# A change to a kernel

A Trainium2 kernel in raw Bass. Each change is traced through the code before it is run; then its result is given, and at the end why.

## The inputs

From the reference program:

~~~python
kernel_name = 'mk_adj_resnorm_d4_adj_r2_ae16e1'
~~~

The reference program's inputs, by name, type and shape:

~~~text
x: float32 [16, 512, 128]
adj: float32 [512, 512]
L0_gnn_alpha_train: float32 [512]
L0_gnn_w: float32 [128, 128]
L0_gnn_d: float32 [128]
L0_gnn_fc_in_w: float32 [128, 128]
L0_gnn_fc_in_b: float32 [128]
L1_gnn_W1: float32 [256, 128]
L1_gnn_b1: float32 [256]
L1_gnn_g1: float32 [256]
L1_gnn_be1: float32 [256]
L1_gnn_W2: float32 [128, 256]
L1_gnn_b2: float32 [128]
L1_gnn_g2: float32 [128]
L1_gnn_be2: float32 [128]
L2_gnn_W: float32 [128, 384]
L3_gnn_W: float32 [128, 128]
L3_gnn_a: float32 [256, 1]
~~~

## The kernel

This version passes the check below. Parts that the changes do not touch are left out, as marked.

~~~python
from contextlib import ExitStack
from math import factorial
import concourse.bass as bass
from concourse import mybir
F32 = mybir.dt.float32
F32R = mybir.dt.float32r
BF16 = mybir.dt.bfloat16
ALU = mybir.AluOpType
ACT = mybir.ActivationFunctionType
AX = mybir.AxisListType
P = 128
B, N, D = 16, 512, 128
NT = N // P
STEPS = 8
DT = 1.0 / STEPS
BABY = 3
H, HD = 4, D // 4
CH = 256 // P
EPS = 1e-5
MASKED = -1.0e30
CREDIT = 2
SLOPE = 0.2
def after(b, per, k=None):
    return (b + CREDIT) * per + (per if k is None else k)
def hold(eng, gate):
    eng.sem_inc(gate, 1)
def flat(ap):
    return ap.rearrange("p a b -> p (a b)")
# ... lines 29 to 34 left out
def setup_constants(nc, ctx, m, ins, bank):
    def sb(name, shape, dt=F32):
        return ctx.enter_context(nc.sbuf_tensor(name, shape, dt))
    m.X = sb("X", [P, B, NT, D])
    m.ident = sb("ident", [P, P])
    m.identb = sb("identb", [P, P], BF16)
    m.neg_half = sb("neg_half", [P, 16])
    m.mask_ij = sb("mask_ij", [P, NT, N], BF16)
    m.mask_ji = sb("mask_ji", [P, NT, N], BF16)
# ... lines 44 to 60 left out
def batch_flat(X, b):
    return X[:, bass.ds(b, 1)].rearrange("p a t d -> p (a t d)")
class Norm:
    def __init__(self, nc, ctx, m, name):
        self.m = m
        self.stats = [ctx.enter_context(nc.sbuf_tensor(f"{name}_stats{k}", [P, 4, 6], F32)) for k in range(2)]
# ... lines 67 to 70 left out
        self.gate = ctx.enter_context(nc.semaphore(f"{name}_gate"))
        self.s_stats, self.s_aggr, self.s_eps, self.s_rstd, self.s_x = (
            ctx.enter_context(nc.semaphore(f"{name}_{x}")) for x in ("stats", "aggr", "eps", "rstd", "x"))
# ... lines 74 to 122 left out
def layer0(nc, m, ins, bank, L1):
    GB = 2
    groups = B // GB
    with ExitStack() as own:
        def sb(name, shape, dt=F32):
            return own.enter_context(nc.sbuf_tensor(name, shape, dt))
        sems = []
        def sem(name):
            sems.append(nc.alloc_semaphore("l0_" + name))
            return sems[-1]
# ... lines 133 to 141 left out
        G = [sb(f"G{k}", [P, BABY, NT, GB * D]) for k in range(2)]
# ... lines 143 to 168 left out
        junk = in_G("junk", [P, N])
# ... lines 170 to 175 left out
        col = sb("col", [P, 5, NT])
        coef = sb("coef", [P, 9])
        Y = sb("Y", [P, 2, NT])
# ... lines 179 to 209 left out
        gate = sem("gate")
        x_st = [sem(f"x_staged{k}") for k in range(GB)]
        x_hi = sem("x_high")
        x_lo = sem("x_low")
# ... lines 214 to 265 left out
        def _(sp):
# ... lines 267 to 305 left out
        def _(act):
# ... lines 307 to 332 left out
            def step(s, par, alive, nth):
                for what, k in order_of(s, "ACT"):
# ... lines 335 to 387 left out
                    elif what == "#v":
                        act.wait_ge(wa_c, 3)
                        for n, f in enumerate((1.0, 1.0 / (1.0 - SLOPE))):
                            act.activation(m.wB[n][:], m.WX[:, D + n:D + n + 1].broadcast_to([P, P]), ACT.Copy,
                                           scale=f).then_inc(wb_c, 1)
# ... lines 393 to 423 left out
        def _(pool):
# ... lines 425 to 468 left out
        def _(dve):
# ... lines 470 to 514 left out
            def step(s, par, alive, nth):
                for what, k in order_of(s, "DVE"):
# ... lines 517 to 595 left out
                    elif what == "#Y":
                        dve.wait_ge(t_Yr, 1)
                        for t in range(NT):
                            dve.wait_ge(v_Y2, t)
                            dve.tensor_tensor_reduce(out=dY[:].rearrange("p t d -> p (t d)"), in0=psum_y[2][:], in1=L[:, t],
                                                     scale=1.0, scalar=0.0, op0=ALU.mult, op1=ALU.add,
# ... lines 602 to 638 left out
                    elif what == "#w":
# ... lines 640 to 647 left out
                        dve.tensor_copy(L1.W3T[:], bank[3][:, 0:D]).then_inc(wt_c, 1)
                    elif what == "#v":
                        dve.wait_ge(wa_ps, 1)
                        for n, (col, f) in enumerate(((0, 1.0), (1, 1.0 - SLOPE), (1, SLOPE))):
                            dve.tensor_scalar(m.WX[:, D + n:D + n + 1], bank[3][:, col:col + 1], f, None, ALU.mult).then_inc(wa_c, 1)
                    elif what == "#D":
                        dve.wait_ge(t_AT, NT)
                        dve.wait_ge(v_mij, 1)
                        for t in range(NT):
                            s_ = slice(t * P, t * P + P)
                            dve.tensor_tensor(A[:, t, s_], A[:, t, s_], m.ident[:], ALU.add).then_inc(v_As, 1)
# ... lines 659 to 682 left out
        def _(pe):
# ... lines 684 to 700 left out
            pe.transpose(bank[7][:, 0:D], w_sb[:], m.ident[:]).then_inc(t_wT, 1)
# ... lines 702 to 706 left out
            def step(s, par, alive, nth):
                for what, k in order_of(s, "PE"):
                    if what in STAGE and not alive[STAGE[what]]:
                        continue
                    if what == "y":
# ... lines 712 to 718 left out
                        else:
                            pe.wait_ge(x_lo, after(b, 1))
# ... lines 721 to 755 left out
                    elif what == "#R":
                        n = RV_FIRST[k - 1]
                        pe.wait_ge(v_R, 9 - n)
                        pe.matmul(bank[7][:, 0:(8 - n) * D], RV[:, n], flat(RV[:, n:8]), start=True, stop=True).then_inc(t_R, 1)
                    elif what == "#Q":
                        pe.wait_ge(v_R, 9)
                        pe.wait_ge(fc_in, 16)
                        for n, (rv, out) in enumerate(Q_BANKS):
                            pe.matmul(out, fc[:], flat(rv), start=True, stop=True).then_inc(t_Q, 1)
                    elif what == "#C":
                        pe.wait_ge(c_bB, 1)
                        for n, (rv, out) in enumerate(C_BANKS):
                            pe.wait_ge(c_Q, n + 1)
                            pe.matmul(out, bB[:], flat(rv), start=True, stop=True).then_inc(t_cB, 1)
# ... lines 770 to 788 left out
                    elif what == "#w":
                        pe.wait_ge(la_w_in, 2 * 16)
                        pe.wait_ge(g_sb, after(B - 1, NT))
                        for n, w in enumerate((L1.w1, L1.w2)):
                            for c in range(CH):
                                pe.transpose(bank[4][:, (n * CH + c) * P:(n * CH + c + 1) * P], w[:, c],
                                             m.ident[:]).then_inc(la_w_ps, 1)
                        pe.wait_ge(w3_in, 2 * 16)
                        pe.transpose(bank[3][:, 0:D], m.WX[:, 0:D], m.ident[:]).then_inc(wt_ps, 1)
                    elif what == "#v":
                        pe.wait_ge(wt_c, 1)
                        pe.matmul(bank[3][:, 0:2], L1.W3T[:], L1.a3[:], start=True, stop=True).then_inc(wa_ps, 1)
# ... lines 801 to 834 left out
class Layer1:
    def __init__(self, nc, m):
        self.first = nc.sbuf_base
        self.at = nc.sbuf_base
        def at(name, shape, dt=F32):
# ... lines 840 to 849 left out
        self.st1 = at("st1", [P, CH, B, 6])
        self.st2 = at("st2", [P, 1, B, 6])
# ... lines 852 to 856 left out
        self.w1 = at("w1", [P, CH, D])
# ... lines 858 to 861 left out
        self.at = 170304
# ... lines 863 to 865 left out
        self.at = 221952
# ... lines 867 to 872 left out
def layer1_rest(nc, ctx, m, bank, L1):
    with ExitStack() as own:
        own.enter_context(nc.sbuf_tensor("layer1_kept", [P, (L1.kept - L1.first) // 4], F32))
# ... lines 876 to 878 left out
def batch_norm_affine(nc, m, name, st, par, aff, channels):
    with ExitStack() as own:
# ... lines 881 to 888 left out
        def _(dve):
# ... lines 890 to 898 left out
        def _(pool):
            pool.wait_ge(agg, channels)
            pool.tensor_scalar(ve[:], mv[:, :, 1], EPS, 1.0, ALU.add, ALU.mult).then_inc(root, 1)
            pool.wait_ge(root, 1)
            pool.tensor_tensor(ve[:], ve[:], m.neg_half[:, 0:channels], ALU.pow).then_inc(root, 1)
def layer1_second(nc, m, bank, W2T, par2, Hb, aff1, O, st2):
    with ExitStack() as own:
        hf = [own.enter_context(nc.sbuf_tensor(f"hf{k}", [P, CH, N], F32)) for k in range(2)]
        relu = own.enter_context(nc.semaphore("relu"))
        o_ps, o_sb, o_st = (own.enter_context(nc.semaphore(f"o_{x}")) for x in ("in_psum", "out", "stats"))
        block = own.enter_context(nc.Block())
        @block.scalar
        def _(act):
            act.sem_inc(relu, CREDIT * CH)
            def step(s, par, alive, nth):
                act.wait_ge(o_ps, after(s - 2, 1))
                for c in range(CH):
                    act.activation(hf[par][:, c], Hb[:, c, bass.ds(s, 1)].rearrange("p a n -> p (a n)"), ACT.Relu,
                                   scale=aff1[:, 0, c:c + 1], bias=aff1[:, 1, c:c + 1]).then_inc(relu, 1)
            pairs(act, B, 1, step)
        @block.vector
        def _(dve):
            dve.sem_inc(o_sb, CREDIT)
            def step(s, par, alive, nth):
                if alive[0]:
                    dve.wait_ge(o_ps, after(s, 1))
                    dve.tensor_scalar(O[:, bass.ds(s, 1)].rearrange("p a n -> p (a n)"), bank[par][:],
                                      par2[:, 0, 0:1], None, ALU.add).then_inc(o_sb, 1)
# ... lines 927 to 933 left out
        def _(pe):
            pe.sem_inc(o_ps, CREDIT)
            def step(s, par, alive, nth):
# ... lines 937 to 940 left out
                last.then_inc(o_ps, 1)
            pairs(pe, B, 1, step)
def staged(text):
    return [(word.split(":")[0], int(word.split(":")[1])) for word in text.split()]
def layer3(nc, own, m, bank, out, rl1_at, ready):
    at = [172352]
    def sb(name, shape, dt=F32):
        return own.enter_context(nc.sbuf_tensor(name, shape, dt))
# ... lines 949 to 955 left out
    def sem(name):
        return own.enter_context(nc.semaphore("c_" + name))
# ... lines 958 to 962 left out
    junk = [over(f"junk3{k}", [P, N], BF16) for k in range(2)]
# ... lines 964 to 967 left out
    mx = [over(f"mx3{k}", [P, NT]) for k in range(2)]
    em = [over(f"em{k}", [P, 2, NT]) for k in range(2)]
    rec = [over(f"rec3{k}", [P, NT]) for k in range(2)]
    at[0] = 205120
# ... lines 972 to 974 left out
    S1, S2_REST, S2_SLOPE = D + 1, D + 2, D + 3
    const = sem("const")
    x_f = sem("x_copied")
    x_ps = sem("x_turned"); x_c = sem("xT_out"); x_hi = sem("xT_high")
    wh_ps = sem("Wh_in_psum"); wh_c = sem("Wh_out")
    s2_ps = sem("s2_rows"); s1_ps = sem("s1_rows")
    s_mx = sem("row_max")
# ... lines 982 to 986 left out
    rcp = sem("reciprocal")
# ... lines 988 to 990 left out
    gate = sem("gate")
    LAST = B - 1
    out_bank = [bank[6], bank[7]]
    PE_ORDER = staged("w0:1 q2:2 w1:1 q3:2 a3:3 i:1 x:0 a0:2 j:0 a1:2 q0:1 q1:1 a2:2")
    ACT_ORDER = staged("L3:2 E0:2 W0:1 W1:1 E1:2 XR:0 G:1 L0:1 L1:1 X:0 L2:1")
    DVE_ORDER = staged("m0:0 m1:0 d0:2 e0:1 e1:1 r0:2 m2:0 e2:1 e3:1 m3:0 r1:2 d1:2 c0:0 c1:0 r2:2 r3:2 b:2 B:2")
# ... lines 997 to 1013 left out
    def sync(sp):
# ... lines 1015 to 1027 left out
        for k in range(2):
            sp.wait_ge(stored[k], 16 + 16 * (B // 2))
# ... lines 1030 to 1034 left out
    def pool_constants(pool):
        pool.sem_inc(x_f, CREDIT)
# ... lines 1037 to 1041 left out
    def pool_copy(pool, s, par, first=False):
        pool.wait_ge(x_ps, after(s - 2, 1))
        pool.wait_ge(ready["X"], after(s, 4))
# ... lines 1045 to 1047 left out
        pool.tensor_copy(flat(Xf[par][:]), batch_flat(m.X, s)).then_inc(x_f, 1)
    def pool_last_root(pool):
        rstd, aggr = norm.rstd[1], norm.aggr[1]
        pool.wait_ge(norm.s_x, after(LAST - 2, 4))
        for h in range(2):
# ... lines 1053 to 1055 left out
            pool.tensor_scalar(rstd[:, two], aggr[:, two, 1], EPS, 1.0, ALU.add, ALU.mult).then_inc(last_eps, 1)
            pool.wait_ge(last_eps, h + 1)
            pool.tensor_tensor(rstd[:, two], rstd[:, two], m.neg_half[:, 0:2], ALU.pow).then_inc(last_rstd, 1)
    def pool_norm(pool, b, par, copied):
        pool.wait_ge(x_f, after(copied, 1))
# ... lines 1061 to 1072 left out
        pairs(pool, B, 4, step, first=4)
    def act_credits(act):
        act.sem_inc(x_c, CREDIT)
        act.sem_inc(x_hi, CREDIT)
# ... lines 1077 to 1080 left out
    def act_items(act):
        def item(name, b, par, nth):
            what, k = name[0], int(name[1]) if name[-1].isdigit() else 0
            if name == "XR":
                act.wait_ge(x_ps, after(b, 1))
                act.wait_ge(s2_ps, after(b - 1, 1))
                act.copy(xTr[:], x_bank(b)[:]).then_inc(x_hi, 1)
            elif what == "X":
                act.wait_ge(x_ps, after(b, 1))
                act.wait_ge(s1_ps, after(b - 2, 1))
                act.wait_ge(wh_ps, after(b - 2, 2))
                act.copy(xT[par][:], x_bank(b)[:]).then_inc(x_c, 1)
# ... lines 1093 to 1104 left out
            elif what == "G":
                act.wait_ge(e_m, after(b, 2))
                act.wait_ge(r_ps, after(b - 2, NT))
                for t in range(NT):
                    act.activation(dg[par][:, t], m.identb[:], ACT.Copy,
                                   scale=em[par][:, 1, t:t + 1]).then_inc(d_g, 1)
# ... lines 1111 to 1115 left out
    def act_last(act, item):
        item("L3", LAST, 1, LAST // 2)
        item("E0", LAST, 1, LAST // 2)
# ... lines 1119 to 1122 left out
    def dve_credits(dve):
        dve.sem_inc(s_mx, CREDIT * NT)
        dve.sem_inc(e_m, CREDIT * 2)
        dve.sem_inc(e_s, CREDIT * NT)
        dve.sem_inc(rcp, CREDIT * 2)
        dve.sem_inc(res, CREDIT * NT)
        norm.credit_dve(dve)
    def dve_items(dve):
        def item(name, b, par, nth):
            what, k = name[0], int(name[1]) if name[-1].isdigit() else 0
            if what == "m":
                dve.wait_ge(s2_ps, after(b, 1))
                dve.wait_ge(s_mx, after(b, NT, k - 1))
                hold(dve, gate)
                dve.tensor_tensor_reduce(out=junk[k % 2][:], in0=s2_bank(b)[:], in1=m.mask_ij[:, k],
                                         scale=1.0, scalar=3.0 * MASKED, op0=ALU.add, op1=ALU.max,
                                         accum_out=mx[par][:, k:k + 1]).then_inc(s_mx, 1)
            elif what == "e":
# ... lines 1141 to 1144 left out
                dve.scalar_tensor_tensor(out=pr[par][:, k], in0=bank[4 + k % 2][:],
                                         scalar=Wh[par][:, k, S2_SLOPE:S2_SLOPE + 1], in1=rl[par][:, k],
                                         op0=ALU.add, op1=ALU.add).then_inc(e_s, 1)
            elif name == "c0":
                dve.wait_ge(s_mx, after(b, NT))
                dve.wait_ge(wh_c, after(b, 2))
                dve.scalar_tensor_tensor(out=em[par][:, 0], in0=Wh[par][:, :, S1], scalar=SLOPE - 1.0, in1=mx[par][:],
                                         op0=ALU.mult, op1=ALU.subtract).then_inc(e_m, 1)
            elif name == "c1":
                dve.wait_ge(e_m, after(b, 2, 1))
                dve.wait_ge(d_g, after(b - 2, NT))
                dve.scalar_tensor_tensor(out=em[par][:, 1], in0=mx[par][:], scalar=-SLOPE, in1=em[par][:, 0],
                                         op0=ALU.mult, op1=ALU.min).then_inc(e_m, 1)
            elif what == "d":
                dve.wait_ge(av, after(b, NT, 2 * k + 2))
                dve.wait_ge(res, after(b - 2, NT))
                dve.reciprocal(rec[par][:, 2 * k:2 * k + 2],
                               out_bank[k][:, 0:2 * (D + 2)].rearrange("p (t d) -> p t d", t=2)[:, :, 0]
                               ).then_inc(rcp, 1)
            elif what == "r":
                h, t = divmod(k, 2)
                if t == 0:
                    dve.wait_ge(rcp, after(b, 2, h + 1))
                    dve.wait_ge(stored[par], (nth + 1) * 16)
                dve.scalar_tensor_tensor(out=r[par][:, k], in0=out_bank[h][:, t * (D + 2) + 1:t * (D + 2) + D + 1],
                                         scalar=rec[par][:, k:k + 1], in1=tile_of(m.X, b, k),
                                         op0=ALU.mult, op1=ALU.add).then_inc(res, 1)
# ... lines 1172 to 1174 left out
            elif what == "B":
                norm.aggregate(dve, b + CREDIT, par)
        return item
    def dve_last(dve, item):
        for h in range(2):
            for name in (f"d{h}", f"r{2 * h}", f"r{2 * h + 1}"):
                item(name, LAST, 1, LAST // 2)
# ... lines 1182 to 1185 left out
            hold(dve, gate)
# ... lines 1187 to 1189 left out
        for h in range(2):
            dve.wait_ge(last_rstd, h + 1)
            hold(dve, gate)
# ... lines 1193 to 1195 left out
    def pe_credits(pe):
        for s in (x_ps, s2_ps, s1_ps):
# ... lines 1198 to 1201 left out
    def pe_items(pe):
        def item(name, b, par, nth):
            what, k = name[0], int(name[1]) if name[-1].isdigit() else 0
            if what == "x":
                pe.wait_ge(x_f, after(b, 1))
                if is_batch(b, 0):
                    pe.wait_ge(*ready["score banks"])
                if is_batch(b, 1):
                    pe.wait_ge(*ready["second wide"])
                pe.wait_ge(wh_c, after(b - 1, 2))
                for t in range(NT):
                    last = pe.transpose(x_bank(b)[:, t * P:t * P + P], Xf[par][:, t], m.ident[:])
                last.then_inc(x_ps, 1)
            elif what == "w":
                pe.wait_ge(x_c, after(b, 1))
                pe.wait_ge(x_hi, after(b, 1))
                if is_batch(b, 0) and k == 1:
                    pe.wait_ge(s_mx, after(0, NT))
                if is_batch(b, 1) and k == 0:
                    pe.wait_ge(*ready["second wide"])
# ... lines 1222 to 1226 left out
            elif what == "j":
                pe.wait_ge(x_hi, after(b, 1))
                pe.wait_ge(s_mx, after(b - 1, NT))
                if is_batch(b, 1):
                    pe.wait_ge(*ready["second wide"])
                pe.matmul(s2_bank(b)[:], wB[1][:], xTr[:], start=True, stop=True).then_inc(s2_ps, 1)
            elif what == "i":
# ... lines 1234 to 1236 left out
                if is_batch(b, 1):
                    pe.wait_ge(*ready["second wide"])
                pe.matmul(s1_bank(b)[:], wB[0][:], xT[par][:], start=True, stop=True).then_inc(s1_ps, 1)
            elif what == "a":
                h, t = divmod(k, 2)
                one_by_one = isinstance(b, int) and b == LAST
                pe.wait_ge(ex, after(b, 2, 1 if one_by_one else 2))
                pe.wait_ge(res, after(b - 1, NT, 2 * h + 2))
                if is_batch(b, 0):
                    for done in ready["ring"]:
# ... lines 1247 to 1254 left out
            elif what == "q":
# ... lines 1256 to 1261 left out
                pe.matmul(bank[4 + k % 2][:], m.identb[:], m.mask_ji[:, k], start=True, stop=False)
                pe.matmul(bank[4 + k % 2][:], onesb[:], flat(dg[par][:]), start=False, stop=True).then_inc(r_ps, 1)
        return item
# ... lines 1265 to 1269 left out
    third.pe_order, third.act_order, third.dve_order = PE_ORDER, ACT_ORDER, DVE_ORDER
    return third
def layers2_3(nc, m, bank, wide, out):
    SCALE = float(HD) ** -0.5
    TILES = H * NT
    EXPS = H * 2
    with ExitStack() as own:
        def sb(name, shape, dt=F32):
            return own.enter_context(nc.sbuf_tensor(name, shape, dt))
        def sem(name):
            return own.enter_context(nc.semaphore(name))
        W, Wr, ones, qk_st, mask_q = m.W2, m.Wr, m.ones_hd, m.qk_st, m.mask_q
        Xf = [sb(f"Xb{k}", [P, NT, D]) for k in range(2)]
        xT = [sb(f"xT{k}", [P, N]) for k in range(2)]
        xTr = [sb(f"xT_{h}", [P, N], F32R) for h in ("hi", "lo")]
        qkT_at = nc.sbuf_base
        qkT = [sb(f"qkT{k}", [P, 4, N], F32R) for k in range(2)]
        Q_LO, Q_HI, K_HI, K_LO = range(4)
        q_st, k_st = qk_st[:, 0], qk_st[:, 1]
# ... lines 1289 to 1295 stand in the diff
                [sb(f"prob1{h}", [P, NT, N]) for h in range(2)] + late]
        half_sum = [sb(f"half_sum{h}", [P, 2, N]) for h in range(H)]
        oT = sb("oT", [P, N])
        denT = sb("denT", [P, N])
        rec = sb("rec", [P, NT, H, 1])
        r = sb("rb", [P, NT, D])
        on = sb("on", [P, N])
        norm1 = Norm(nc, own, m, "n1")
        norm = Norm(nc, own, m, "n2")
        bn = sem("bn_applied"); b_ps = sem("bn_turned"); res1 = sem("residual1")
        x_f = sem("x_in_place")
        x_ps = sem("x_turned"); x_hi = sem("xT_high"); x_c = sem("xT_out"); x_lo = sem("xT_low")
        q_ps = sem("q_in_psum"); q_hi = sem("q_high"); q_lo = sem("q_low")
        k_ps = sem("k_in_psum"); k_hi = sem("k_high"); k_lo = sem("k_low")
# ... lines 1310 to 1317 stand in the diff
        o_c = sem("outT_out"); d_c = sem("denominatorT_out")
        o_ps = sem("out_turned"); d_ps = sem("denominator_turned")
        rcp = sem("reciprocal"); o_n = sem("out_divided"); o_r = sem("residual")
        gate = sem("gate")
        STACKED = 3 * 16
        third = layer3(nc, own, m, bank, out, qkT_at,
                       {"O": (bn, after(B - 1, 1)), "X": norm.s_x, "score banks": (s_mx, after(B - 1, TILES)),
# ... lines 1325 to 1343 stand in the diff
                for name, back in items:
                    if alive[back]:
                        act_on(name, s - back, (par + back) % 2, s, alive)
            pairs(eng, B, depth, step, last=last)
        def tail(text, items, second, third_item):
            backs = dict(items)
            for word in text.split():
                name, b = word.split(".")
                b = int(b)
                if name[0] == "3":
# ... lines 1354 to 1360 stand in the diff
                sp.sem_inc(row_in[h], CREDIT * 16)
                sp.sem_inc(stacked[h], CREDIT * STACKED)
            def transfer(name, b, bp, s, alive):
                h = int(name[2])
# ... lines 1365 to 1374 stand in the diff
                    sp.wait_ge(k_lo, after(b, 1))
                    hold(sp, gate)
                    for g, (q, k) in enumerate(((Q_HI, K_HI), (Q_HI, K_LO), (Q_LO, K_HI))):
                        sp.dma_start(qk_st[g * HD:(g + 1) * HD, :, h].bitcast(F32),
                                     qkT[bp][h * HD:(h + 1) * HD, q:k + 1:k - q].bitcast(F32)).then_inc(stacked[h], 16)
            run(sp, SP_ORDER, transfer)
# ... lines 1381 to 1387 stand in the diff
                n.credit_pool(pool)
            def work(name, b, bp, s, alive):
                if name == "g1":
                    norm1.root_and_shift(pool, b + CREDIT, bp)
                elif name == "g2":
                    norm.root_and_shift(pool, b + CREDIT, bp)
                elif name == "X":
                    pool.wait_ge(norm1.s_x, after(b, 4))
# ... lines 1396 to 1402 stand in the diff
                    h = int(name[1])
                    pool.wait_ge(t_exp, after(b, EXPS, 2 * h + 2))
# ... lines 1405 to 1430 stand in the diff
                n.credit_apply(act)
            def projections_free(b):
                for h in range(H):
                    act.wait_ge(stacked[h], after(b - 2, STACKED))
                act.wait_ge(s_ps, after(b - 2, TILES))
            def work(name, b, bp, s, alive):
                if name == "N":
                    act.wait_ge(b_ps, after(b - 1, 1))
                    hold(act, gate)
                    act.activation(on[:], m.O[:, bass.ds(b, 1)].rearrange("p a n -> p (a n)"), ACT.Identity,
                                   scale=m.aff2[:, 0, 0:1], bias=m.aff2[:, 1, 0:1]).then_inc(bn, 1)
                elif name == "Y":
                    norm1.apply_act(act, b + CREDIT, bp, Xf[bp], lambda k: Xf[bp][:, k])
                elif name == "y":
                    norm.apply_act(act, b + CREDIT, bp, r, lambda k: tile_of(m.X, b, k))
                elif name == "xh":
                    act.wait_ge(x_ps, after(b, 1))
                    act.wait_ge(k_ps, after(b - 1, 1))
                    act.copy(xTr[0][:], ring["x"][:]).then_inc(x_hi, 1)
                elif name == "xc":
                    act.wait_ge(x_ps, after(b, 1))
                    act.wait_ge(v_ps, after(b - 2, 1))
                    act.copy(xT[bp][:], ring["x"][:]).then_inc(x_c, 1)
                elif name == "qh":
                    projections_free(b)
                    act.wait_ge(q_ps, after(b, 1))
                    act.copy(qkT[bp][:, Q_HI], ring["q"][:]).then_inc(q_hi, 1)
                elif name == "kh":
                    projections_free(b)
                    act.wait_ge(k_ps, after(b, 1))
                    act.copy(qkT[bp][:, K_HI], ring["k"][:]).then_inc(k_hi, 1)
                elif name == "vc":
                    act.wait_ge(v_ps, after(b, 1))
                    act.wait_ge(av, after(b - 2, NT))
                    act.copy(flat(v[bp][:]), ring["v"][:]).then_inc(v_c, 1)
                elif name[0] == "E":
                    k = int(name[1])
                    h, half = divmod(k, 2)
                    act.wait_ge(t_ps, after(b, H, h + 1))
                    if k == 0:
                        act.wait_ge(av, after(b - 2, NT))
                        act.wait_ge(h_sum, after(b - 2, H))
                    if k == 4:
                        act.wait_ge(av, after(b - 1, NT))
# ... lines 1475 to 1486 stand in the diff
                    act.copy(denT[:], ring["D0"][:]).then_inc(d_c, 1)
                elif name == "f":
# ... lines 1489 to 1504 stand in the diff
            norm.credit_dve(dve)
            def work(name, b, bp, s, alive):
                if name == "R":
                    dve.wait_ge(b_ps, after(b, 1))
                    dve.wait_ge(x_ps, after(b - 2, 1))
                    dve.wait_ge(x_f, after(b - 2, 1))
                    hold(dve, gate)
                    dve.tensor_tensor(flat(Xf[bp][:]), ring["T"][:], batch_flat(m.X, b), ALU.add).then_inc(res1, 1)
                elif name == "B":
                    dve.wait_ge(res1, after(b, 1))
                    norm1.statistics(dve, b + CREDIT, bp, Xf[bp])
                    norm1.aggregate(dve, b + CREDIT, bp)
                elif name == "ql":
                    dve.wait_ge(q_hi, after(b, 1))
                    dve.tensor_tensor(qkT[bp][:, Q_LO], ring["q"][:], qkT[bp][:, Q_HI].bitcast(F32),
                                      ALU.subtract).then_inc(q_lo, 1)
                elif name == "kl":
                    dve.wait_ge(k_hi, after(b, 1))
# ... lines 1523 to 1539 stand in the diff
                    dve.wait_ge(d_ps, after(b, 1))
                    dve.wait_ge(o_n, after(b - 1, 1))
                    dve.reciprocal(rec[:, :, :, 0],
                                   ring["d"][:].rearrange("p (t h d) -> p t h d", h=H, d=HD)[:, :, :, 0]
                                   ).then_inc(rcp, 1)
                elif name == "c2":
                    dve.wait_ge(o_ps, after(b, 1))
                    dve.wait_ge(rcp, after(b, 1))
                    dve.wait_ge(norm.s_x, after(b - 1, 4))
# ... lines 1549 to 1568 stand in the diff
            pe.sem_inc(dn, CREDIT * 2)
            pe.sem_inc(av, CREDIT * NT)
            def wait_for_bank(s, alive, item):
                was = [True] * len(alive) if not isinstance(s, int) else [0 <= s - 1 - k < B for k in range(len(alive))]
                turns = [(s - 1, was, i) for i in RING] + [(s, alive, i) for i in RING]
                at = [name for name, _ in RING].index(item)
                for then, live, (name, back) in turns[at + len(RING) - 1::-1]:
# ... lines 1576 to 1586 stand in the diff
                    wait_for_bank(s, alive, name)
                if name == "T":
                    pe.wait_ge(bn, after(b, 1))
                    for t in range(NT):
                        last = pe.transpose(out[:, t * P:t * P + P], on[:, t * P:t * P + P], m.ident[:])
                    last.then_inc(b_ps, 1)
                elif name == "x":
                    pe.wait_ge(norm1.s_x, after(b, 4))
                    for t in range(NT):
                        last = pe.transpose(out[:, t * P:t * P + P], Xf[bp][:, t], m.ident[:])
                    last.then_inc(x_ps, 1)
                elif name == "q":
                    pe.wait_ge(x_lo, after(b, 1))
                    three_pass(pe, out[:], [h[:, 0:D] for h in Wr], [h[:] for h in xTr]).then_inc(q_ps, 1)
                elif name == "k":
                    pe.wait_ge(x_lo, after(b, 1))
                    three_pass(pe, out[:], [h[:, D:2 * D] for h in Wr], [h[:] for h in xTr]).then_inc(k_ps, 1)
                elif name == "v":
                    pe.wait_ge(x_c, after(b, 1))
                    for t in range(NT):
                        last = pe.matmul(out[:, t * P:t * P + P], xT[bp][:, t * P:t * P + P], W[:, 2 * D:],
# ... lines 1608 to 1634 stand in the diff
                            q = slice(32 * j, 32 * j + 32)
                            last = pe.matmul(bank[j][32 * c:32 * c + 32, :], m.identb[q, q], mask_q[q, c],
                                             start=False, stop=True, skip_group_check=True)
                    last.then_inc(t_ps, 1)
                elif name[0] == "D":
                    k = int(name[1])
                    if k == 0:
                        pe.wait_ge(h_sum, after(b, H))
                    for h in range(H):
                        last = pe.matmul(ring["D0"][h * HD:(h + 1) * HD, :], ones[:], half_sum[h][:, k],
                                         start=(k == 0), stop=(k == 1), skip_group_check=True)
                    last.then_inc(dn, 1)
                elif name[0] == "V":
                    k = int(name[1])
                    if k == 0:
                        pe.wait_ge(v_c, after(b, 1))
                        pe.wait_ge(t_exp, after(b, EXPS))
                    for h in range(H):
                        c = slice(h * HD, (h + 1) * HD)
                        last = pe.matmul(ring["V0"][c, :], v[bp][:, k, c], prob[bp][h][:, k],
                                         start=(k == 0), stop=(k == NT - 1), skip_group_check=True)
                    last.then_inc(av, 1)
                elif name == "o":
                    pe.wait_ge(o_c, after(b, 1))
                    for t in range(NT):
                        last = pe.transpose(out[:, t * P:t * P + P], oT[:, t * P:t * P + P], m.ident[:])
                    last.then_inc(o_ps, 1)
                elif name == "d":
                    pe.wait_ge(d_c, after(b, 1))
# ... lines 1664 to 1675 stand in the diff
        wide = [ctx.enter_context(nc.psum_tensor(f"wide{k}", [P, 1024], F32)) for k in range(2)]
        bank = [w[:, k * 512:k * 512 + 512] for w in wide for k in range(2)]
        bank += [ctx.enter_context(nc.psum_tensor(f"bank{k}", [P, 512], F32))[:] for k in range(4, 8)]
        m = Memory()
        setup_constants(nc, ctx, m, ins, bank)
        L1 = Layer1(nc, m)
        layer0(nc, m, ins, bank, L1)
        with ExitStack() as second:
            layer1_rest(nc, second, m, bank, L1)
            layers2_3(nc, m, bank, wide, out)
_INS = ["x", "adj", "L0_gnn_alpha_train", "L0_gnn_w", "L0_gnn_d", "L0_gnn_fc_in_w", "L0_gnn_fc_in_b",
        "L1_gnn_W1", "L1_gnn_b1", "L1_gnn_g1", "L1_gnn_be1", "L1_gnn_W2", "L1_gnn_b2", "L1_gnn_g2", "L1_gnn_be2",
        "L2_gnn_W", "L3_gnn_W", "L3_gnn_a"]
def kernel(**inputs):
    import numpy as _np
    import concourse.bacc as _bacc
# ... lines 1692 to 1694 left out
    for name in _INS:
        a = _np.ascontiguousarray(inputs[name])
        arrays[f"in_{name}_dram"] = a
        ins[name] = nc.dram_tensor(f"in_{name}_dram", a.shape, mybir.dt.from_np(a.dtype), kind="ExternalInput").ap()
    out = nc.dram_tensor("out_0_dram", (B, N, D), F32, kind="ExternalOutput").ap()
# ... lines 1700 to 1702 left out
~~~

## The check

Each version is built for the chip and then run in the instruction-level simulator with its race detector on. The run must end, and the outputs must be finite and agree with the reference within bounds. A version can fail by a data race, a semaphore race, a deadlock, NaN or inf, wrong values, a read of memory that it has not written, or a refusal by the build. The simulator fills memory that was never written with NaN and refuses most reads of bytes that still belong to an earlier tile.

## Change 1, to the kernel above

~~~diff
--- before.py
+++ after.py
@@ -1289,7 +1289,7 @@
         v = [sb(f"v{k}", [P, NT, D]) for k in range(2)]
         junk = [sb(f"junk{k}", [P, N], BF16) for k in range(2)]
         mx = [sb(f"mx{k}", [P, TILES]) for k in range(2)]
-        neg_row = [sb(f"neg_row{k}", [2 * NT, P], F32R) for k in range(2)]
+        neg_row = sb("neg_row", [TILES, P], F32R)
         late = [sb(f"prob{h}", [P, NT, N]) for h in (2, 3)]
         prob = [[nc.alloc_sbuf_tensor_at(f"prob0{h}", [P, NT, N], F32, offset=m.ah_at + h * NT * N * 4)
                  for h in range(2)] + late,
@@ -1310,8 +1310,7 @@
         v_ps = sem("v_in_psum"); v_c = sem("v_out")
         stacked = [sem(f"stacked{h}") for h in range(H)]
         s_ps = sem("scores"); s_mx = sem("row_max")
-        n_ps = [sem(f"max_turned{p}") for p in range(2)]
-        n_row = [sem(f"neg_row_out{p}") for p in range(2)]
+        n_ps = sem("max_turned"); n_row = sem("neg_row_out")
         row_in = [sem(f"row_in{h}") for h in range(H)]
         t_ps = sem("scores_t"); t_exp = sem("exp_done"); h_sum = sem("half_sums")
         dn = sem("denominators"); av = sem("values")
@@ -1325,19 +1324,25 @@
                         "second wide": (t_exp, after(B - 1, EXPS)),
                         "ring": ((rcp, after(B - 1, 1)), (o_n, after(B - 1, 1)))})
         block = own.enter_context(nc.Block())
-        PE_ORDER = staged("t0:3 s0:2 m:3 D0:4 D1:4 V0:4 V1:4 s1:2 t1:3 s2:2 V2:4 V3:4 s3:2 x:1 t2:3 s4:2 n:2 d:4 o:4 "
-                          "s5:2 T:0 q:1 t3:3 s6:2 k:1 v:2 s7:2")
-        ACT_ORDER = staged("kh:2 E0:3 mr:3 N:0 E1:3 Y:1 e:4 E2:3 E3:3 y:5 f:4 xh:1 xc:1 nr:2 E4:3 E5:3 qh:1 E6:3 E7:3 vc:2")
-        DVE_ORDER = staged("u5:2 R:0 ql:1 u6:2 u7:2 kl:1 B:0 u0:1 b:4 u1:1 u2:1 u3:1 u4:1 c1:3 c2:3")
-        POOL_ORDER = staged("xl:1 r:4 S2:3 X:1 S3:3 g1:0 g2:4 S0:2 S1:2")
-        SP_ORDER = staged("st3:1 dn1:0 st0:0 dn0:0 st1:0 dn3:0 dn2:0 st2:0")
-        RING = [(name, back) for name, back in PE_ORDER if name in ("T", "x", "q", "k", "v", "n", "m", "D0", "V0", "d", "o")]
-        ring = {name: bank[6 + n % 2] for n, (name, _) in enumerate(RING)}
+        PE_ORDER = staged("v:4 k:3 t2:5 D0:6 D1:6 s0:3 x:2 n:4 t3:5 d:6 T:0 s1:3 o:6 t0:4 V0:5 V1:5 s2:3 q:2 t1:4 V2:5 V3:5 s3:3")
+        ACT_ORDER = staged("E0:5 E1:5 Y:2 qh:3 E2:5 E3:5 f:6 vc:4 kh:3 N:0 E4:5 E5:5 e:6 xc:2 nr:4 E6:5 E7:5 y:7 xh:2")
+        DVE_ORDER = staged("ql:3 b:7 u3:4 kl:3 u0:3 R:0 c1:6 u1:3 B:0 c2:6 u2:3 r:6")
+        POOL_ORDER = staged("X:2 g2:7 S0:5 S1:5 xl:2 S2:5 S3:5 g1:0")
+        SP_ORDER = staged("dn2:1 st3:1 st0:0 st1:0 dn3:1 dn0:0 st2:0 dn1:0")
+        ring = {name: bank[6 + k] for name, k in staged("T:1 x:1 k:0 v:1 q:1 n:0 D0:1 V0:0 d:0 o:1")}
+        RING = [item for item in PE_ORDER if item[0] in ring]
+        ROWS = [bank[0], bank[1], bank[4], bank[5]]
+        SHARED = 2
         def released(name, b):
-            return {"x": (x_c, after(b, 1)), "q": (q_lo, after(b, 1)), "k": (k_lo, after(b, 1)),
-                    "v": (v_c, after(b, 1)), "n": (n_row[0], after(b, 1)), "m": (n_row[1], after(b, 1)),
-                    "D0": (d_c, after(b, 1)), "V0": (o_c, after(b, 1)), "d": (rcp, after(b, 1)),
-                    "o": (o_n, after(b, 1)), "T": (res1, after(b, 1))}[name]
+            return {"x": (x_hi, after(b, 1)), "q": (q_lo, after(b, 1)), "k": (k_lo, after(b, 1)),
+                    "v": (v_c, after(b, 1)), "n": (n_row, after(b, 1)), "D0": (d_c, after(b, 1)),
+                    "V0": (o_c, after(b, 1)), "d": (rcp, after(b, 1)), "o": (o_n, after(b, 1)),
+                    "T": (res1, after(b, 1))}[name]
+        def before(name, b, kind):
+            names = [n for n, _ in PE_ORDER]
+            at = names.index(name)
+            k = max(range(len(names)), key=lambda k: (names[k][0] == kind, (k - at - 1) % len(names)))
+            return int(names[k][1]), b + dict(PE_ORDER)[name] - PE_ORDER[k][1] - (k > at)
         def run(eng, items, act_on, last=None):
             depth = 1 + max(back for _, back in items)
             def step(s, par, alive, nth):
@@ -1354,7 +1359,7 @@
                     third_item(name[1:], b, b % 2, b // 2)
                 else:
                     s = b + backs[name]
-                    second(name, b, b % 2, s, [0 <= s - k < B for k in range(6)])
+                    second(name, b, b % 2, s, [0 <= s - k < B for k in range(8)])
         @block.sync
         def _(sp):
             for h in range(H):
@@ -1365,10 +1370,10 @@
                 sp.wait_ge(t_ps, after(b - 1, H, h + 1))
                 hold(sp, gate)
                 if name[0] == "d":
-                    sp.wait_ge(n_row[h // 2], after(b, 1))
+                    sp.wait_ge(n_row, after(b, 1))
                     hold(sp, gate)
                     sp.dma_start(q_st[3 * HD:3 * HD + 1, h].bitcast(F32).rearrange("a (t p) -> a t p", p=P),
-                                 neg_row[h // 2][h % 2 * NT:h % 2 * NT + NT].bitcast(F32)).then_inc(row_in[h], 16)
+                                 neg_row[h * NT:h * NT + NT].bitcast(F32)).then_inc(row_in[h], 16)
                 else:
                     sp.wait_ge(q_lo, after(b, 1))
                     hold(sp, gate)
@@ -1381,7 +1386,7 @@
             third.sync(sp)
         @block.gpsimd
         def _(pool):
-            for s in (x_f, x_lo, o_r):
+            for s in (x_f, x_lo):
                 pool.sem_inc(s, CREDIT)
             pool.sem_inc(h_sum, CREDIT * H)
             for n in (norm1, norm):
@@ -1396,7 +1401,7 @@
                     hold(pool, gate)
                     pool.tensor_copy(batch_flat(m.X, b), flat(Xf[bp][:])).then_inc(x_f, 1)
                 elif name == "xl":
-                    pool.wait_ge(x_c, after(b, 1))
+                    pool.wait_ge(x_hi, after(b, 1))
                     pool.wait_ge(k_ps, after(b - 1, 1))
                     pool.tensor_tensor(xTr[1][:], xT[bp][:], xTr[0][:].bitcast(F32), ALU.subtract).then_inc(x_lo, 1)
                 elif name[0] == "S":
@@ -1405,26 +1410,21 @@
                     pool.wait_ge(dn, after(b - 1, 2))
                     pool.tensor_tensor(flat(half_sum[h][:]), flat(prob[bp][h][:, 0:2]), flat(prob[bp][h][:, 2:4]),
                                        ALU.add).then_inc(h_sum, 1)
-                elif name == "r":
-                    pool.wait_ge(o_n, after(b, 1))
-                    pool.wait_ge(x_f, after(b, 1))
-                    hold(pool, gate)
-                    pool.tensor_tensor(flat(r[:]), flat(r[:]), batch_flat(m.X, b), ALU.add).then_inc(o_r, 1)
-            run(pool, POOL_ORDER, work, last=16)
+            run(pool, POOL_ORDER, work, last=18)
             third.pool_constants(pool)
             third.pool_copy(pool, 0, 0, first=True)
-            tail("S2.14 S3.14 r.13 g2.13 S0.15 S1.15", POOL_ORDER, work, None)
+            tail("g2.12 S0.14 S1.14 S2.14 S3.14", POOL_ORDER, work, None)
             third.pool_copy(pool, 1, 1, first=True)
-            tail("S2.15 r.14 S3.15 g2.14", POOL_ORDER, work, None)
+            tail("g2.13 S0.15 S1.15 S2.15 S3.15 g2.14", POOL_ORDER, work, None)
             third.pool_copy(pool, 2, 0, first=True)
             third.pool_copy(pool, 3, 1, first=True)
-            tail("r.15 g2.15", POOL_ORDER, work, None)
+            tail("g2.15", POOL_ORDER, work, None)
             third.pool_norm(pool, 0, 0, 3)
             third.pool_rest(pool)
         @block.scalar
         def _(act):
             third.act_credits(act)
-            for s in (bn, x_hi, x_c, q_hi, k_hi, v_c, n_row[0], n_row[1], o_c, d_c):
+            for s in (bn, x_hi, x_c, q_hi, k_hi, v_c, n_row, o_c, d_c):
                 act.sem_inc(s, CREDIT)
             act.sem_inc(t_exp, CREDIT * EXPS)
             for n in (norm1, norm):
@@ -1475,12 +1475,11 @@
                         act.wait_ge(h_sum, after(b - 1, H))
                     act.activation(flat(prob[bp][h][:, 2 * half:2 * half + 2]), wide[half][:], ACT.Exp,
                                    scale=SCALE).then_inc(t_exp, 1)
-                elif name in ("nr", "mr"):
-                    p = "nm".index(name[0])
-                    act.wait_ge(n_ps[p], after(b, 1))
-                    for h in (2 * p, 2 * p + 1):
+                elif name == "nr":
+                    act.wait_ge(n_ps, after(b, 1))
+                    for h in range(H):
                         act.wait_ge(row_in[h], after(b - 1, 16))
-                    act.activation(neg_row[p][:], ring[name[0]][0:2 * NT, 0:P], ACT.Copy, scale=-1.0).then_inc(n_row[p], 1)
+                    act.activation(neg_row[:], ring["n"][0:TILES, 0:P], ACT.Copy, scale=-1.0).then_inc(n_row, 1)
                 elif name == "e":
                     act.wait_ge(dn, after(b, 2))
                     act.wait_ge(d_ps, after(b - 1, 1))
@@ -1489,16 +1488,17 @@
                     act.wait_ge(av, after(b, NT))
                     act.wait_ge(o_ps, after(b - 1, 1))
                     act.copy(oT[:], ring["V0"][:]).then_inc(o_c, 1)
-            run(act, ACT_ORDER, work, last=17)
+            run(act, ACT_ORDER, work, last=18)
             item = third.act_items(act)
-            tail("E0.15 3XR.0 mr.15 E1.15 3X.0 e.14 E2.15 E3.15 y.13 f.14 E4.15 E5.15 3W0.0 3W1.0 E6.15 E7.15 3XR.1 3G.0 3L0.0 "
-                 "3L1.0 3X.1 3L2.0 e.15 3L3.0 y.14 3E0.0 f.15 3W0.1 3W1.1 3E1.0 3XR.2 3G.1 3L0.1 3L1.1 3X.2 3L2.1 y.15", ACT_ORDER, work, item)
+            tail("E0.14 E1.14 E2.14 E3.14 f.13 vc.15 E4.14 E5.14 e.13 nr.15 E6.14 E7.14 3XR.0 3X.0 y.12 E0.15 E1.15 3W0.0 "
+                 "E2.15 E3.15 f.14 3W1.0 E4.15 E5.15 e.14 E6.15 E7.15 3G.0 3L0.0 3L1.0 y.13 3XR.1 3L2.0 3L3.0 3X.1 f.15 e.15 "
+                 "3E0.0 3W0.1 3W1.1 y.14 3E1.0 3XR.2 3G.1 3L0.1 3L1.1 3X.2 3L2.1 y.15", ACT_ORDER, work, item)
             pairs(act, B, 4, third.in_order(item, third.act_order), last=B, first=3)
             third.act_last(act, item)
         @block.vector
         def _(dve):
             third.dve_credits(dve)
-            for s in (res1, q_lo, k_lo, rcp, o_n):
+            for s in (res1, q_lo, k_lo, rcp, o_n, o_r):
                 dve.sem_inc(s, CREDIT)
             dve.sem_inc(s_mx, CREDIT * TILES)
             norm1.credit_dve(dve)
@@ -1523,17 +1523,16 @@
                     dve.tensor_tensor(qkT[bp][:, K_LO], ring["k"][:], qkT[bp][:, K_HI].bitcast(F32),
                                       ALU.subtract).then_inc(k_lo, 1)
                 elif name[0] == "u":
-                    k = int(name[1])
-                    pair, i = divmod(k, NT)
-                    for hh in range(2):
-                        tile = 2 * k + hh
-                        col = (2 * pair + hh) * NT + i
+                    i = int(name[1])
+                    for h in range(H):
+                        tile = i * H + h
+                        col = h * NT + i
                         dve.wait_ge(s_ps, after(b, TILES, tile + 1))
                         dve.wait_ge(s_mx, after(b, TILES, tile - 1))
                         if tile == 0:
-                            dve.wait_ge(n_ps[1], after(b - 2, 1))
+                            dve.wait_ge(n_ps, after(b - 2, 1))
                         hold(dve, gate)
-                        dve.tensor_tensor_reduce(out=junk[hh][:], in0=bank[4 + hh][:], in1=m.mask_ij[:, i],
+                        dve.tensor_tensor_reduce(out=junk[h % 2][:], in0=ROWS[h][:], in1=m.mask_ij[:, i],
                                                  scale=1.0, scalar=3.0 * MASKED, op0=ALU.add, op1=ALU.max,
                                                  accum_out=mx[bp][:, col:col + 1]).then_inc(s_mx, 1)
                 elif name == "c1":
@@ -1549,20 +1548,25 @@
                     dve.tensor_tensor(r[:].rearrange("p t (h d) -> p t h d", h=H),
                                       ring["o"][:].rearrange("p (t h d) -> p t h d", h=H, d=HD),
                                       rec[:].broadcast_to([P, NT, H, HD]), ALU.mult).then_inc(o_n, 1)
+                elif name == "r":
+                    dve.wait_ge(o_n, after(b, 1))
+                    dve.wait_ge(x_f, after(b, 1))
+                    hold(dve, gate)
+                    dve.tensor_tensor(flat(r[:]), flat(r[:]), batch_flat(m.X, b), ALU.add).then_inc(o_r, 1)
                 elif name == "b":
                     dve.wait_ge(o_r, after(b, 1))
                     norm.statistics(dve, b + CREDIT, bp, r)
                     norm.aggregate(dve, b + CREDIT, bp)
-            run(dve, DVE_ORDER, work, last=16)
+            run(dve, DVE_ORDER, work, last=18)
             item = third.dve_items(dve)
-            tail("u5.15 u6.15 u7.15 b.13 3m0.0 3m1.0 3m2.0 3m3.0 c1.14 c2.14 3c0.0 3c1.0 3m0.1 3m1.1 b.14 3e0.0 3e1.0 3m2.1 3e2.0 "
-                 "3e3.0 c1.15 c2.15 3m3.1 3c0.1 3c1.1 b.15", DVE_ORDER, work, item)
+            tail("b.12 u3.15 c1.13 c2.13 r.13 3m0.0 3m1.0 3m2.0 3m3.0 b.13 3c0.0 3c1.0 c1.14 c2.14 r.14 b.14 3e0.0 3e1.0 "
+                 "3m0.1 3m1.1 3e2.0 3e3.0 c1.15 c2.15 r.15 3m2.1 3m3.1 3c0.1 3c1.1 b.15", DVE_ORDER, work, item)
             pairs(dve, B, 3, third.in_order(item, third.dve_order), last=B, first=2)
             third.dve_last(dve, item)
         @block.tensor
         def _(pe):
             third.pe_credits(pe)
-            for s in (b_ps, x_ps, q_ps, k_ps, v_ps, n_ps[0], n_ps[1], o_ps, d_ps):
+            for s in (b_ps, x_ps, q_ps, k_ps, v_ps, n_ps, o_ps, d_ps):
                 pe.sem_inc(s, CREDIT)
             pe.sem_inc(s_ps, CREDIT * TILES)
             pe.sem_inc(t_ps, CREDIT * H)
@@ -1576,11 +1580,11 @@
                     if live[back] and ring[name] is ring[item]:
                         pe.wait_ge(*released(name, then - back))
                         return
-            SPARE = {("T", 0): 14, ("x", 1): 3, ("k", 1): 2, ("s0", 2): 5, ("s1", 2): 3, ("s2", 2): 3, ("s3", 2): 2, ("s4", 2): 2}
+            SPARE = {("T", 0): 12, ("T", 1): 5, ("x", 2): 3, ("q", 2): 3, ("k", 3): 2, ("s0", 3): 4, ("s1", 3): 3, ("s2", 3): 3}
             def work(name, b, bp, s, alive):
                 product(name, b, bp, s, alive)
-                for _ in range(SPARE.get((name, s), 0) if isinstance(s, int) and s < 3 else 0):
-                    pe.matmul(bank[0][:], m.identb[:], m.mask_ji[:, 0], start=True, stop=True)
+                for _ in range(SPARE.get((name, s), 0) if isinstance(s, int) and s < 4 else 0):
+                    pe.matmul(bank[2][:], m.identb[:], m.mask_ji[:, 0], start=True, stop=True)
             def product(name, b, bp, s, alive):
                 out = ring.get(name)
                 if out is not None:
@@ -1608,27 +1612,32 @@
                                          start=True, stop=True)
                     last.then_inc(v_ps, 1)
                 elif name[0] == "s":
-                    k = int(name[1])
-                    pair, i = divmod(k, NT)
-                    if k == 0:
+                    i = int(name[1])
+                    if i == 0:
                         pe.wait_ge(q_hi, after(b, 1))
                         pe.wait_ge(k_hi, after(b, 1))
-                    for hh in range(2):
-                        pe.wait_ge(s_mx, after(b, TILES, 2 * k + hh - 1))
-                        c = slice((2 * pair + hh) * HD, (2 * pair + hh + 1) * HD)
-                        pe.matmul(bank[4 + hh][:], qkT[bp][c, Q_HI, i * P:i * P + P], qkT[bp][c, K_HI],
+                    pe.wait_ge(s_mx, after(b, TILES, i * H))
+                    h, bt = before(name, b, "t")
+                    if not isinstance(bt, int) or bt >= 0:
+                        pe.wait_ge(t_exp, after(bt, EXPS, 2 * h + 1))
+                    for h in range(H):
+                        c = slice(h * HD, h * HD + HD)
+                        pe.matmul(ROWS[h][:], qkT[bp][c, Q_HI, i * P:i * P + P], qkT[bp][c, K_HI],
                                   start=True, stop=True).then_inc(s_ps, 1)
-                elif name in ("n", "m"):
-                    p = "nm".index(name)
-                    pe.wait_ge(s_mx, after(b, TILES, (p + 1) * TILES // 2))
-                    pe.transpose(out[0:2 * NT, 0:P], mx[bp][:, 2 * NT * p:2 * NT * (p + 1)], m.ident[:]).then_inc(n_ps[p], 1)
+                elif name == "n":
+                    pe.wait_ge(s_mx, after(b, TILES))
+                    pe.transpose(out[0:TILES, 0:P], mx[bp][:], m.ident[:]).then_inc(n_ps, 1)
                 elif name[0] == "t":
                     k = int(name[1])
                     pe.wait_ge(row_in[k], after(b, 16))
                     pe.wait_ge(stacked[k], after(b, STACKED))
-                    for j in range(NT):
-                        if j % 2 == 0:
-                            pe.wait_ge(t_exp, after(b, EXPS, 2 * k - 1 + j // 2))
+                    pe.wait_ge(t_exp, after(b, EXPS, 2 * k))
+                    i, bs = before(name, b, "s")
+                    if isinstance(bs, int) and bs >= B:
+                        i, bs = NT - 1, B - 1
+                    for j in (2, 3, 0, 1):
+                        if j < SHARED:
+                            pe.wait_ge(s_mx, after(bs, TILES, i * H + j + 1))
                         pe.matmul(bank[j][:], k_st[:, k, j * P:j * P + P], q_st[:, k], start=True, stop=True)
                     for c in range(4):
                         for j in range(NT):
@@ -1664,12 +1673,12 @@
                     for t in range(NT):
                         last = pe.transpose(out[:, t * P:t * P + P], denT[:, t * P:t * P + P], m.ident[:])
                     last.then_inc(d_ps, 1)
-            run(pe, PE_ORDER, work, last=17)
+            run(pe, PE_ORDER, work, last=18)
             item = third.pe_items(pe)
             pe.wait_ge(third.const, 3)
-            tail("t0.15 m.15 3x.0 D0.14 D1.14 V0.14 t1.15 V1.14 3j.0 V2.14 V3.14 t2.15 d.14 o.14 3w0.0 3w1.0 t3.15 3i.0 3x.1 3j.1 "
-                 "D0.15 D1.15 V0.15 V1.15 V2.15 3q0.0 3q1.0 V3.15 3w0.1 3q2.0 3w1.1 3q3.0 d.15 o.15 3i.1 3x.2 3a0.0 3j.2 3a1.0 "
-                 "3q0.1 3q1.1 3a2.0", PE_ORDER, work, item)
+            tail("v.15 t2.14 D0.13 D1.13 n.15 t3.14 3x.0 d.13 o.13 t0.15 3j.0 V0.14 V1.14 t1.15 3w0.0 V2.14 V3.14 3w1.0 t2.15 "
+                 "D0.14 D1.14 3i.0 t3.15 d.14 o.14 V0.15 V1.15 3x.1 V2.15 V3.15 3j.1 D0.15 D1.15 3q0.0 3q1.0 d.15 3w0.1 3q2.0 "
+                 "3w1.1 3q3.0 o.15 3i.1 3x.2 3a0.0 3j.2 3a1.0 3q0.1 3q1.1 3a2.0", PE_ORDER, work, item)
             pairs(pe, B, 4, third.in_order(item, third.pe_order), first=3)
 def build(nc, ins, out):
     with ExitStack() as ctx:
~~~

### Trace

1. The hunks, in the diff's order.
 - `neg_row`: two [8,128] tiles become one [16,128].
 - `n_ps`, `n_row`: pairs become single semaphores.
 - The five order strings are rewritten, backs now up to 7. `ring` names banks 6 and 7 explicitly. `ROWS` is banks 0, 1, 4, 5. `released` and `before` change.
 - `tail`: alive range 8.
 - SP: `dn` reads rows `h*NT`.
 - Pool: `r` leaves, `xl` waits on `x_hi`, last=18, new tail.
 - ACT: one `nr`, last=18, new tail.
 - DVE: `u` covers one row tile for four heads, `r` arrives, `o_r` credit moves, new tail.
 - PE: `SPARE` on bank 2, new `s`, `n`, `t`, new tail.

2. neg_row. `pe.transpose(out[0:TILES, 0:P], mx[bp][:], m.ident[:])` turns [128,16] into [16,128]. ACT negates it from partition 0 into 16 rows. u writes `col = h * NT + i`, so head h holds rows 4h to 4h+3, which is what the DMA reads. `nr` for b waits on all four `row_in` of b-1, so the single buffer is not overwritten early. `mx[bp]` is rewritten only after `n_ps` of b-2. The index agrees.

3. Space. The tile shrinks the layout by 512 bytes per partition. Later buffers move down, while layer3 uses fixed offsets 172352 and 205120. Could an overlay now meet a live buffer? The total base and `over` are left out, so the sum cannot be formed; nothing printed shows a collision.

4. Ring banks. In PE order, bank 7 carries v, D0, x, T, o, q; bank 6 carries k, n, d, V0. The guards are therefore:
 - v waits on `q_lo` of the previous q, D0 on `v_c`, x on `d_c`, T on `x_hi`, o on `res1`, q on `o_n`;
 - k waits on `o_c`, n on `k_lo`, d on `n_row`, V0 on `rcp`.

 Is `x_hi` enough, since `xc` also reads x? ACT now issues `xc:2` before `xh:2`; the Trainium skill's PSUM page calls the ScalarE queue strict FIFO, and the later copy's increment comes after the earlier copy. The same fact covers `xl`, which reads `xT` and `xTr[0]`. `v` keeps its own `x_c` wait.

5. Shared banks 0 and 1. The t and s items alternate: t2, s0, t3, s1, t0, s2, t1, s3.
 - `before("s0",b,"t")` gives t2 of b+3-5 = b-2, wait `2h+1` = 5, so E4, which read wide[0], is done.
 - s1 gives t3 of b-2, count 7, E6. s2 gives t0 of b-1, count 1, E0. s3 gives t1 of b-1, count 3, E2.
 - At b=0 those are negative integers and are skipped; no t has run.
 - t0 gives s1 of b+1, tiles 5 and 6 counted for j=0, 1. t1 gives s2 of b+1. t2 gives s3 of b+5-3-1 = b+1. t3 gives s0 of b+2.
 - At b=15, b+1 = 16 clamps to i=3, b=15.

 Banks 2 and 3 are held by `t_exp(b, 2k)`, both halves of the previous head. Banks 4 and 5 are held by `s_mx` at i*H. Every bank has its reader's wait.

6. SPARE writes bank 2 only for s<4. The first t is t0 at s=4 and runs behind it on PE. No engine reads bank 2 in between.

7. Deadlock in a middle step s.
 - s2(s-3) waits on E0(s-4), the first ACT item of step s+1. ACT must end step s with y(s-7) and xh(s-2). y needs g2(s-7) from `b:7`, early on DVE; xh needs x and k, both already issued. E0 needs t0(s-4), issued before s2, and av and h_sum of s-6, from step s-1. It closes.
 - s3 waits on E2(s-4), behind Y(s-1) and qh(s-2). qh needs q(s-2), issued before s3. It closes.
 - q waits on c2(s-6), which waits on y(s-7), ahead of xh on ACT. It closes.
 - T waits on xh(s-2), behind E6 and E7 of s-5; t3(s-5) precedes T. It closes.
 - t3 needs dn3(b), which SP issues after st0 and st1 of b+1; those need k_lo(b+1) and t1(b), both earlier. It closes.

8. Singles. prob heads 2 and 3 are single: E4(b) waits on av and h_sum of b-1, from V:5 in step s-1 and S:5 in pool step s-1. half_sum waits on dn(b-1). `rb`: c2(b) waits on `norm.s_x(b-1)`, and DVE `r` waits on `o_n` and `x_f` before its in-place add; `b` waits on `o_r`. The credit for `o_r` is now added on DVE, its incrementing engine.

9. Tail coverage. With last=18 inclusive, as the old lists imply, step 19 begins with v.15, t2.14, D0.13, n.15; E0.14; b.12, u3.15; g2.12, S.14. Steps 20 to 22 list t2.15, t3.15, V.15, D.15, o.15, y.15, b.15, g2.15. No item is missing or repeated.

10. Tail order. d.14 finds n and k dead and falls back to V0.14, `o_c`, from f.14, placed before e.14. o.13 falls back to D0.13, `d_c`. D0.14 uses `o_n` of 13: c2.13 needs y.12, which ACT issues before E0.15. 3w1.0 needs the four 3m.0, after r.13. 3W1.0 precedes E4.15, and 3w1.0 precedes t2.15. V0.15 needs c1.14, behind 3c0.0, which needs 3W1.0. D0.15 needs c2.14, which needs y.13, behind pool_copy 1 and g2.13. 3a0.0 needs o_n of 15: c2.15, y.14, o.15 all precede. 3j.2 needs 3m3.1, after r.15. No cycle appears.

11. Layer 3 handover. "score banks" waits on all of s_mx for batch 15 and "second wide" on all of t_exp; together they also cover the scores now in banks 0 and 1.

12. Weighing. No printed line yields a fault. The riskiest new access is s and t sharing banks 0 and 1, closed by `t_exp(bt, 2h+1)` and `s_mx(bs, i*H+j+1)`. What remains is the 512-byte shift against the fixed offsets, and the left-out Norm and `pairs`. A pass is forecast.

Verdict before the run: it passes the check (chance of passing: 77 in 100).

### Result

The version passed the check. It also gave the right result on a Trainium2 chip.

## Why change 1 passed

A near version failed with a data race:

~~~text
PsumBankConflict: PSUM bank conflict (core 0): PE WRITE(bank7) and the earlier Activation READ(bank7) both use PSUM bank 7, partitions 0-31, and nothing orders them: the earlier instruction is Activation instruction #279 and engine PE is only synchronized with Activation instructions through #278.
Prior Instruction I-4893 : ACT TensorCopy wait:S[k_in_psum]>=2 out=[dt.float32r@xT_hi_set:[[512, 128], [1, 512]]] in=[dt.float32@bank7_set:[[512, 128], [1, 512]]]  update:S[xT_high]++1
[cut]
~~~

From that version to this one:

~~~diff
--- before.py
+++ after.py
@@ -1330,10 +1330,10 @@
         POOL_ORDER = staged("X:2 g2:7 S0:5 S1:5 xl:2 S2:5 S3:5 g1:0")
         SP_ORDER = staged("dn2:1 st3:1 st0:0 st1:0 dn3:1 dn0:0 st2:0 dn1:0")
-        ring = {name: bank[6 + k] for name, k in staged("T:1 x:1 k:0 v:1 q:0 n:0 D0:1 V0:0 d:0 o:1")}
+        ring = {name: bank[6 + k] for name, k in staged("T:1 x:1 k:0 v:1 q:1 n:0 D0:1 V0:0 d:0 o:1")}
         RING = [item for item in PE_ORDER if item[0] in ring]
         ROWS = [bank[0], bank[1], bank[4], bank[5]]
         SHARED = 2
         def released(name, b):
-            return {"x": (x_c, after(b, 1)), "q": (q_lo, after(b, 1)), "k": (k_lo, after(b, 1)),
+            return {"x": (x_hi, after(b, 1)), "q": (q_lo, after(b, 1)), "k": (k_lo, after(b, 1)),
                     "v": (v_c, after(b, 1)), "n": (n_row, after(b, 1)), "D0": (d_c, after(b, 1)),
                     "V0": (o_c, after(b, 1)), "d": (rcp, after(b, 1)), "o": (o_n, after(b, 1)),
@@ -1402,5 +1402,5 @@
                     pool.tensor_copy(batch_flat(m.X, b), flat(Xf[bp][:])).then_inc(x_f, 1)
                 elif name == "xl":
-                    pool.wait_ge(x_c, after(b, 1))
+                    pool.wait_ge(x_hi, after(b, 1))
                     pool.wait_ge(k_ps, after(b - 1, 1))
                     pool.tensor_tensor(xTr[1][:], xT[bp][:], xTr[0][:].bitcast(F32), ALU.subtract).then_inc(x_lo, 1)
~~~

The place most easily broken is bank 7 between `x` and `T`. `ACT_ORDER` used to run `xh:1 xc:1`, so `x_c` marked the last read of `ring["x"]`. The change reverses this to `xc:2 ... xh:2`, so the last reader is now `act.copy(xTr[0][:], ring["x"][:]).then_inc(x_hi, 1)`. The line that keeps it right is `"x": (x_hi, after(b, 1))` in `released`, on which `T` waits.

The near version still released `x` on `x_c`. Its message names the ACT read of bank 7 that writes `xT_hi` and increments `xT_high`: this is `xh`. Its wait `k_in_psum>=2` equals `after(b - 1, 1)` at b=0. In step 2 only `xc` is then covered, likely #278, while `xh` is #279. The PE write is likely `T` of batch 2, whose other wait, `bn`, is met by `N`, ahead of both copies.

The rule, from the message and from the Trainium skill's PSUM page, is that two engines' accesses to one bank and quadrant need an order. The release must therefore cover the last reader.

`xl` reads `xTr[0]`, which `xh` writes. Its old `x_c` wait would also have left that read unordered (not run alone); `x_hi` covers it.

The trace in hindsight. Step 4 decided it: it asked whether `x_hi` suffices although `xc` also reads `x`, and used the new order `xc:2` before `xh:2`. That is the near version's failing place. Its inference that the later increment covers the earlier copy goes a little beyond the page's "strict FIFO"; the run accepted it in the simulator.

Recounted: the `before` results, counts 5, 7, 1 and 3, the clamp to i=3, b=15, and the fallbacks of `d.14` and `o.13`.

Step 3 rested on left-out layout lines, step 9 on the inclusive `last`, and step 12 named banks 0 and 1 as riskiest rather than bank 7. The pass settles the 512-byte shift and the tail orders for this build; the chip result was also right.

To carry over. When a reorder swaps two readers of one PSUM bank on an engine, check that the next writer's wait, and every consumer of the later copy's output, follows the semaphore of the reader that is now last.
